# A change to a kernel

A Trainium2 kernel in Tile for eight cores. Each change is traced through the code before it is run; then its result is given, and at the end why.

## The inputs

From the reference program:

~~~python
kernel_name = 'mk_recurrent_d1_jaxref_r8_c731ec'
~~~

The reference program's inputs, by name, type and shape, before any split over the cores:

~~~text
L0_attn_inputs: bfloat16 [32, 256, 128]
L0_attn_Wq: bfloat16 [128, 64]
L0_attn_Wk: bfloat16 [128, 64]
L0_attn_Wg1: bfloat16 [128, 16]
L0_attn_Wg2: bfloat16 [16, 64]
L0_attn_Wv: bfloat16 [128, 128]
L0_attn_Wg: bfloat16 [128, 128]
L0_attn_bg: bfloat16 [128]
L0_attn_Wo: bfloat16 [128, 128]
L0_ffn_router_w: bfloat16 [8, 128]
L0_ffn_w1: bfloat16 [8, 128, 256]
L0_ffn_w2: bfloat16 [8, 256, 128]
~~~

## The kernel

This version passes the check below.

~~~python
import numpy as np
import ml_dtypes
from concourse import mybir, bass
from concourse.libnrt import PhysicalAddress
from concourse.replica_groups import logical_to_physical_core_id, get_dma_mask_from_physical
BF = mybir.dt.bfloat16
F32 = mybir.dt.float32
U32 = mybir.dt.uint32
A = mybir.AluOpType
AF = mybir.ActivationFunctionType
X = mybir.AxisListType.X
NE = 8
LN_EPS = 1e-5
GN_EPS = 1e-5
def input_shard_spec():
    return {"L0_attn_inputs": (("core_a", "core_b", "hbm"), None, None)}
def _constants():
    ident = np.eye(128, dtype=np.float32)
    rep = np.zeros((4, 4, 4, 4, 4, 4, 8), np.float32)
    for k in range(4):
        for h in range(4):
            for c in range(4):
                rep[k, h, c, c, k, h, :] = 1.0
    rep = np.tile(rep.reshape(64, 512), (2, 1))
    sel = np.zeros((4, 4, 8, 4, 8), np.float32)
    for h in range(4):
        sel[:, h, :, h, :] = np.eye(8, dtype=np.float32) - 0.125
    ctr = np.eye(128, dtype=np.float32) - 1.0 / 128
    rep = np.stack([rep * (np.arange(128) // 64 == s)[:, None] for s in range(2)], 1).reshape(128, 1024)
    full = np.concatenate([rep, sel.reshape(128, 32), ctr], axis=1)
    return ident.astype(ml_dtypes.bfloat16), full.astype(ml_dtypes.bfloat16)
ORDER = """
ms0:POOL wu0:PE wu1:PE ms1:POOL wu2:PE wu3:PE st0:DVE xTt0:PE xTt1:PE xTc0:ACT wu4:PE pv0:POOL st1:DVE ln0:ACT
pv:POOL wu5:PE xTc1:ACT rw1:PE wu6:PE pv1:POOL wu7:PE pk1:POOL nb0:DVE wg1:PE rw2:DVE ln1:ACT pk0:POOL
xnb0:DVE rw3:PE wu8:PE xna0:POOL rw4:DVE wu9:PE nb1:DVE wg2:DVE lg:PE xna1:ACT xnb1:DVE pq:POOL xnTt0:PE
r1:DVE coll:POOL wg3:PE wu10:PE r2:DVE xnTc0:ACT xnTt1:PE xnTc1:ACT wg4:DVE q0m:PE r3:DVE v0m:PE q0c:DVE
r4:ACT kg0:PE v0c:ACT H17:PE r5:DVE ab0:ACT v1m:PE d0s:DMA qk1m:PE e10:ACT v1c:DVE kvm1:PE qk1c:ACT kg1:PE
l10:ACT d1s:DMA Z1:PE ab1:DVE vc1:ACT gl0:DVE e11:ACT kv01:DVE Z0:PE l11:ACT gh0:ACT gl1:DVE kvm0:PE dv0:DMA
r6:PE go0:DVE gh1:ACT dk0:DMA r7:DVE gm01:PE vc0:ACT dq0:DMA go1:POOL tabS:ACT dk1:DMA sc01:DVE dv1:DMA
dwd:DMA kv00:DVE gm00:PE sz0:ACT dq1:DMA H12:PE sz1:ACT sc00:DVE gm02:PE kv03:POOL tab1:ACT gm13:PE kv02:DVE
gm03:PE sc02:DVE qs01:POOL G12:ACT sc03:DVE gm10:PE G17:ACT qs00:POOL H15:PE qs02:DVE H07:PE G15:ACT qs03:DVE
gm11:PE G07:ACT H00:PE kv10:POOL kv13:DVE dwb00:DMA kv12:DVE G00:ACT H14:PE dwb01:DMA sc13:DVE dwb11:DMA
kv11:POOL H02:PE G14:ACT dwb10:DMA sc10:DVE O0:PE qs13:POOL G02:ACT H03:PE sc11:DVE gm12:PE G03:ACT qs10:POOL
H05:PE W00:DVE sq0:ACT H10:PE W02:POOL qs11:DVE G05:ACT Y00:PE n00:DVE W07:DVE G10:ACT H13:PE n10:DVE sc12:DVE
Y07:PE oe0:ACT W03:POOL Y02:PE G13:ACT n20:DVE H04:PE W14a:DVE n30:DVE H06:PE qs12:DVE G04:ACT n40:DVE W05:DVE
O1:PE W15a:POOL G06:ACT n50:DVE Y03:PE W04:DVE n60:POOL H01:PE W10:DVE W17a:POOL sq1:ACT Y04:PE G01:ACT
n70:DVE n01:DVE H16:PE n80:POOL W06:DVE Y05:PE oe1:ACT n11:POOL gr0:POOL W01:DVE G16:ACT H11:PE n21:DVE Y06:PE
W17b:DVE W12:POOL G11:ACT n31:DVE Y01:PE og0:DVE n41:DVE W16a:DVE ot0:PE ye0:ACT n51:DVE W11:DVE Y10:PE
tab2:ACT oc0:DVE W14b:POOL Y16a:PE n61:DVE Y17b:PE W16b:DVE sp0:PE n71:DVE si0:ACT Y16b:PE W13:POOL n81:DVE
Y15a:PE se0:ACT gr1:DVE Y12:PE sg0:DVE Y17a:PE og1:DVE Y11:PE fin0:DVE ot1:PE W15b:POOL Y13:PE oc1:ACT Y14a:PE
send0:POOL sp1:PE si1a:ACT Y15b:PE sg1a:DVE Y14b:PE fin1a:DVE si1b:ACT send1a:POOL sg1b:DVE fin1b:DVE
send1:POOL
""".split()
def kernel(tc, ins, outs):
    nc = tc.nc
    out = outs[0] if isinstance(outs, (list, tuple)) else outs
    w = {k.replace("L0_attn_", "").replace("L0_ffn_", "f_"): v for k, v in ins.items()}
    c_id, c_rest = _constants()
    idram = nc.inline_tensor(c_id, name="ident")
    cdram = nc.inline_tensor(c_rest, name="consts")
    PE, V, S_, G, D = nc.tensor, nc.vector, nc.scalar, nc.gpsimd, nc.sync
    ENG = {"DVE": V, "POOL": G}
    with (
        tc.sbuf_pool(name="sb", bufs=1) as sb,
        tc.sbuf_pool(name="wk", bufs=2) as wk,
        tc.psum_pool(name="ps", bufs=1) as ps,
        tc.tile_pool(name="dr", bufs=1, space=bass.MemoryType.DRAM) as dr,
        tc.manual_schedule(),
    ):
        P = {}
        def bank(key, dt=F32, shape=(128, 512), tag="m", bufs=3):
            P[key] = ps.tile(list(shape), dt, name=tag, tag=tag, bufs=bufs)
            return P[key]
        def T(name, shape, dt=BF):
            return sb.tile(list(shape), dt, name=name)
        tord = lambda ap: ap.rearrange("q (p j) -> q j p", j=4)
        nat = lambda ap: ap.rearrange("q (j p) -> q j p", j=4)
        h8 = lambda t: t.rearrange("p j (h v) -> p (j h) v", v=8)
        b8 = lambda ap: ap.unsqueeze(2).to_broadcast([128, 8, 8])
        flat = lambda t: t.rearrange("p c t -> p (c t)")
        flat3 = lambda t: t.rearrange("d a b c -> d (a b c)")
        rows = lambda a: a.rearrange("(r c) t -> r (c t)", c=4)
        recv = [T(f"recv{i}", (128, 8, 512)) for i in range(2)]
        fin = [T(f"fin{i}", (128, 4, 128)) for i in range(2)]
        xt = T("xt", (128, 2, 4, 128))
        ident = T("ident", (128, 128))
        cst = T("cst", (128, 1184))
        rep = cst[:, 0:1024].rearrange("p (s c q) -> p s c q", s=2, c=4)
        sel = cst[:, 1024:1056]
        ctr = cst[:, 1056:1184]
        wkk = T("wkk", (128, 64))
        wv = T("wv", (128, 128))
        wq = T("wq", (128, 64))
        wg1 = T("wg1", (128, 16))
        wg2 = T("wg2", (16, 64))
        rw = T("rw", (8, 128))
        w1s = T("w1s", (128, NE, 256))
        w2s = T("w2s", (128, NE, 2, 128))
        wg = T("wg", (128, 128))
        bg = T("bg", (1, 128))
        wo = T("wo", (128, 128))
        ones = T("ones", (1, 128))
        warm = T("warm", (128, 512))
        wkr = T("wkr", (128, 2, 4, 4, 8))
        wvr = T("wvr", (128, 2, 4, 4, 8))
        wqkp = T("wqkp", (128, 2, 64))
        wvp = T("wvp", (128, 128))
        st = T("st", (128, 8, 6), F32)
        mv = T("mv", (128, 8, 2), F32)
        rstd = T("rstd", (128, 8), F32)
        nb = T("nb", (128, 8), F32)
        lnv = T("lnv", (128, 8), F32)
        xn = T("xn", (128, 2, 4, 128))
        xT = T("xT", (128, 2, 512))
        xnT = T("xnT", (128, 2, 512))
        rwT = T("rwT", (128, 8))
        rT = T("rT", (128, 2, 8))
        wg1T = T("wg1T", (16, 128))
        w12 = T("w12", (128, 64))
        ab = [T(f"ab{u}", (128, 256), F32) for u in range(2)]
        gl = [T(f"gl{u}", (128, 256), F32) for u in range(2)]
        gf = [T(f"gf{u}", (128, 256), F32) for u in range(2)]
        ghi = [T(f"ghi{u}", (128, 256)) for u in range(2)]
        glo = [T(f"glo{u}", (128, 256)) for u in range(2)]
        ls = T("ls", (128, 8, 8), F32)
        mx = T("mx", (128, 8, 8), F32)
        le = T("le", (128, 8, 8), F32)
        dd = T("dd", (128, 8), F32)
        wr = T("wr", (128, 2, 8, 4))
        wT = T("wT", (64, 128))
        wb = T("wb", (128, 2, 8, 512))
        vr = [T(f"vr{u}", (128, 4, 512)) for u in range(2)]
        kr = [T(f"kr{u}", (128, 4, 512)) for u in range(2)]
        qr = [T(f"qr{u}", (128, 4, 512)) for u in range(2)]
        qkv = T("qkv", (128, 4, 512))
        S = [T(f"S{u}", (128, 4, 512)) for u in range(2)]
        hb = {}
        sq = [T(f"sq{u}", (128, 4, 128), F32) for u in range(2)]
        sqa = T("sqa", (128, 64, 4), F32)
        sqb = T("sqb", (128, 64, 2), F32)
        gz = [T(f"gz{u}", (128, 4, 128)) for u in range(2)]
        gr = [T(f"gr{u}", (128, 4, 128)) for u in range(2)]
        og = [T(f"og{u}", (128, 4, 128)) for u in range(2)]
        ob = [T(f"ob{u}", (128, 4, 128)) for u in range(2)]
        se = T("se", (128, 4, 128))
        ogT = [T(f"ogT{u}", (128, 4, 128)) for u in range(2)]
        nv = [T(f"nv{u}", (128, 64), F32) for u in range(2)]
        nr = [T(f"nr{u}", (128, 64), F32) for u in range(2)]
        na = [T(f"na{u}", (128, 64), F32) for u in range(2)]
        npp = [T(f"np{u}", (128, 64), F32) for u in range(2)]
        ye = T("ye", (128, 4, 128), F32)
        g2 = [T(f"g2{u}", (128, 4, 128)) for u in range(2)]
        sg = [T(f"sg{u}", (128, 4, 128)) for u in range(2)]
        dq = [dr.tile([2, 128, 512], BF, name=f"dq{u}") for u in range(2)]
        wd = dr.tile([64, 128], BF, name="wd")
        xs = w["inputs"].rearrange("(u s) l d -> u (s l) d", u=2)
        for u in range(2):
            D.dma_start(out=xt[:, u], in_=xs[u].rearrange("(p j) d -> p j d", j=4))
        S_.dma_start(out=ident[:], in_=idram[:, :])
        S_.preload_act_table_set("natural_log_exp_and_others")
        G.dma_start(out=wkk[:], in_=w["Wk"][:, :])
        G.dma_start(out=wv[:], in_=w["Wv"][:, :])
        D.dma_start(out=cst[:], in_=cdram[:, :])
        D.dma_start(out=rw[:], in_=w["f_router_w"][:, :])
        D.dma_start(out=wg1[:], in_=w["Wg1"][:, :])
        D.dma_start(out=wg2[:], in_=w["Wg2"][:, :])
        D.dma_start(out=wq[:], in_=w["Wq"][:, :])
        D.dma_start(out=w1s[:], in_=w["f_w1"].rearrange("e d f -> d e f"))
        D.dma_start(out=wg[:], in_=w["Wg"][:, :])
        D.dma_start(out=bg[:], in_=w["bg"][:].unsqueeze(0))
        D.dma_start(out=wo[:], in_=w["Wo"][:, :])
        D.dma_start(out=w2s[:], in_=w["f_w2"].rearrange("e (p i) d -> p e i d", i=2))
        V.memset(ones[:], 1.0)
        V.memset(warm[:], 0.0)
        wp = [ps.tile([128, 2, 512], F32, name=f"wp{i}", tag="h", bufs=2) for i in range(1)]
        X_ = {}
        for i in range(11):
            X_[f"wu{i}"] = lambda e: PE.matmul(wp[0][:, 0], warm[:, 0:128], warm[:], start=True, stop=True)
        def step(*names):
            def deco(f):
                for n in names:
                    X_[n] = f
                return f
            return deco
        def transposes(key, src):
            tp = bank(key, BF, (128, 4, 128))
            for j in range(4):
                PE.transpose(tp[:, j], src[:, j], ident[:])
        def evac(e, dst, src, scale=1.0):
            if e == "ACT":
                S_.activation(dst, src, AF.Copy, scale=scale)
            elif scale == 1.0:
                V.tensor_copy(dst, src)
            else:
                V.tensor_scalar(dst, src, scale, None, A.mult)
        k4 = wkk[:].rearrange("d (h c k) -> d c k h", h=4, c=4)
        v4 = wv[:].rearrange("d (h c v) -> d c h v", h=4, c=4)
        for c in range(2):
            X_[f"pk{c}"] = lambda e, c=c: G.tensor_copy(wkr[:, c], k4[:, c].unsqueeze(3).to_broadcast([128, 4, 4, 8]))
            X_[f"pv{c}"] = lambda e, c=c: G.tensor_copy(wvr[:, c], v4[:, c].unsqueeze(1).to_broadcast([128, 4, 4, 8]))
        @step("pq")
        def _(e):
            for i, t in enumerate((wq, wkk)):
                G.tensor_copy(wqkp[:, i].rearrange("d (k s) -> d k s", k=4), t[:].rearrange("d (s k) -> d k s", k=4))
        @step("pv")
        def _(e):
            for h in range(4):
                G.tensor_copy(wvp[:, h * 32:h * 32 + 32].rearrange("d (v c) -> d v c", c=4), wv[:, h * 32:h * 32 + 32].rearrange("d (c v) -> d v c", c=4))
        for u in range(2):
            X_[f"xTt{u}"] = lambda e, u=u: transposes(f"xT{u}", xt[:, u])
            X_[f"xTc{u}"] = lambda e, u=u: evac(e, xT[:, u].rearrange("p (j t) -> p j t", j=4), P[f"xT{u}"][:])
            X_[f"xnTt{u}"] = lambda e, u=u: transposes(f"xnT{u}", xn[:, u])
            X_[f"xnTc{u}"] = lambda e, u=u: evac(e, xnT[:, u].rearrange("p (j t) -> p j t", j=4), P[f"xnT{u}"][:])
            def f_st(e, u=u):
                for j in range(4):
                    V.bn_stats(st[:, u * 4 + j], xt[:, u, j])
                for j in range(4):
                    V.bn_aggr(mv[:, u * 4 + j], st[:, u * 4 + j])
            X_[f"st{u}"] = f_st
            def f_ln(e, u=u):
                s4 = slice(u * 4, u * 4 + 4)
                S_.activation(lnv[:, s4], mv[:, s4, 1], AF.Ln, bias=LN_EPS)
                S_.activation(rstd[:, s4], lnv[:, s4], AF.Exp, scale=-0.5)
            X_[f"ln{u}"] = f_ln
            def f_nb(e, u=u):
                s2 = slice(u * 4 + 2, u * 4 + 4)
                V.scalar_tensor_tensor(nb[:, s2], mv[:, s2, 0], -1.0, rstd[:, s2], A.mult, A.mult)
            X_[f"nb{u}"] = f_nb
            def f_xna(e, u=u):
                for j in (0, 1):
                    k = u * 4 + j
                    V.tensor_scalar(xn[:, u, j], xt[:, u, j], mv[:, k, 0:1], rstd[:, k:k + 1], A.subtract, A.mult)
            X_[f"xna{u}"] = f_xna
            def f_xnb(e, u=u):
                for j in (2, 3):
                    k = u * 4 + j
                    if e == "ACT":
                        S_.activation(xn[:, u, j], xt[:, u, j], AF.Identity, bias=nb[:, k:k + 1], scale=rstd[:, k:k + 1])
                    else:
                        ENG[e].tensor_scalar(xn[:, u, j], xt[:, u, j], rstd[:, k:k + 1], nb[:, k:k + 1], A.mult, A.add)
            X_[f"xnb{u}"] = f_xnb
            def f_kg(e, u=u):
                kg = bank(f"kg{u}", F32, (128, 256))
                xsq = xnT[:, u].rearrange("d (j s p) -> d s j p", j=4, s=2)
                for s in range(2):
                    PE.matmul(kg[s * 64:(s + 1) * 64], w12[:], xsq[:, s], start=True, stop=True)
            X_[f"kg{u}"] = f_kg
            def f_ab(e, u=u):
                if e == "ACT":
                    S_.activation(ab[u][:], P[f"kg{u}"][:], AF.Abs)
                else:
                    V.tensor_scalar(ab[u][:].bitcast(U32), P[f"kg{u}"][:].bitcast(U32), 0x7FFFFFFF, None, A.bitwise_and)
            X_[f"ab{u}"] = f_ab
            X_[f"e1{u}"] = lambda e, u=u: S_.activation(ab[u][:], ab[u][:], AF.Exp, scale=-1.0)
            X_[f"l1{u}"] = lambda e, u=u: S_.activation(ab[u][:], ab[u][:], AF.Ln, bias=1.0)
            def f_gl(e, u=u):
                V.scalar_tensor_tensor(tord(gl[u][:]), nat(P[f"kg{u}"][:]), 0.0, nat(ab[u][:]), A.min, A.subtract)
                V.memset(gl[u][:, 0:1], -1e6)
            X_[f"gl{u}"] = f_gl
            def f_gh(e, u=u):
                S_.activation(ghi[u][:], gl[u][:], AF.Exp, scale=1.0 / 16)
                S_.activation(gf[u][:], gl[u][:], AF.Exp, scale=1.0 / 16)
            X_[f"gh{u}"] = f_gh
            X_[f"go{u}"] = lambda e, u=u: ENG[e].tensor_tensor(glo[u][:], gf[u][:], ghi[u][:], A.subtract)
        X_["rw1"] = lambda e: PE.transpose(bank("rw1", BF, (128, 8))[:], rw[:], ident[0:8, 0:8])
        X_["rw2"] = lambda e: V.tensor_copy(rwT[:], P["rw1"][:])
        X_["rw3"] = lambda e: PE.matmul(bank("rw3", F32, (128, 8))[:], ctr, rwT[:], start=True, stop=True)
        @step("rw4")
        def _(e):
            V.tensor_copy(rT[:, 0], P["rw3"][:])
            V.tensor_tensor(rT[:, 1], P["rw3"][:], rT[:, 0], A.subtract)
        X_["wg1"] = lambda e: PE.transpose(bank("wg1", BF, (16, 128))[:], wg1[:], ident[:])
        X_["wg2"] = lambda e: V.tensor_copy(wg1T[:], P["wg1"][:])
        X_["wg3"] = lambda e: PE.matmul(bank("wg3", F32, (128, 64))[:], wg1T[:], wg2[:], start=True, stop=True)
        X_["wg4"] = lambda e: V.tensor_copy(w12[:].rearrange("d (k s) -> d k s", k=4), P["wg3"][:].rearrange("d (s k) -> d k s", k=4))
        @step("lg")
        def _(e):
            lg = bank("lg", F32, (128, 8, 8), "y", 1)
            for u in range(2):
                for j in range(4):
                    for i in range(2):
                        PE.matmul(lg[:, u * 4 + j], xT[:, u, j * 128:(j + 1) * 128], rT[:, i], start=(u == 0 and j == 0 and i == 0), stop=(i == 1), skip_group_check=True)
        X_["r1"] = lambda e: V.tensor_tensor(ls[:], P["lg"][:], b8(rstd[:]), A.mult)
        @step("r2")
        def _(e):
            for k in range(8):
                V.max(mx[:, k], ls[:, k])
        @step("r3")
        def _(e):
            V.tensor_tensor(dd[:], mx[:, :, 1], mx[:, :, 0], A.subtract)
            V.tensor_tensor(le[:], ls[:], b8(mx[:, :, 0]), A.subtract)
        @step("r4")
        def _(e):
            S_.activation(dd[:], dd[:], AF.Exp)
            S_.activation(le[:], le[:], AF.Exp)
        @step("r5")
        def _(e):
            V.tensor_scalar(dd[:], dd[:], 1.0, None, A.add)
            V.tensor_tensor(ls[:], ls[:], b8(mx[:, :, 1]), A.is_ge)
            V.reciprocal(dd[:], dd[:])
            V.tensor_tensor(ls[:], ls[:], le[:], A.mult)
            V.tensor_tensor(wr[:].rearrange("p u e j -> p u j e"), ls[:].rearrange("p (u j) e -> p u j e", u=2),
                            b8(dd[:]).rearrange("p (u j) e -> p u j e", u=2), A.mult)
        X_["r6"] = lambda e: PE.transpose(bank("r6", BF, (64, 128))[:], wr[:].rearrange("p u e j -> p (u e j)"), ident[:])
        X_["r7"] = lambda e: V.tensor_copy(wT[:], P["r6"][:])
        X_["dwd"] = lambda e: D.dma_start(out=wd[:], in_=wT[:])
        for u in range(2):
            for i in range(2):
                X_[f"dwb{u}{i}"] = lambda e, u=u, i=i: D.dma_start(out=wb[:, u, i * 4:i * 4 + 4].rearrange("p e t -> p (e t)"),
                                                                  in_=wd[u * 32 + i * 16:u * 32 + i * 16 + 16].rearrange("r p -> (r p)").partition_broadcast(128))
        for c in range(4):
            def f_kvm(e, c=c):
                p = bank(f"kv{c}", F32, (128, 2, 512), "h", 2)
                PE.matmul(p[:, 1], flat3(wvr[:, c]), xnT[:, 0], start=True, stop=True)
                PE.matmul(p[:, 0], flat3(wkr[:, c]), xnT[:, 0], start=True, stop=True)
            X_[f"kvm{c}"] = f_kvm
            X_[f"vc{c}"] = lambda e, c=c: S_.activation(vr[0][:, c], P[f"kv{c}"][:, 1], AF.Copy, scale=0.5)
            X_[f"kv0{c}"] = lambda e, c=c: V.tensor_tensor(tord(kr[0][:, c]), nat(P[f"kv{c}"][:, 0]), nat(vr[0][:, c]), A.mult)
            for u in range(2):
                if u == 1 or c > 1:
                    X_[f"kv{u}{c}"] = lambda e, u=u, c=c: ENG[e].tensor_tensor(kr[u][:, c], kr[u][:, c], vr[u][:, c], A.mult)
        for u in range(2):
            cs = slice((2, 0)[u], 4)
            ts = slice(cs.start * 512, 2048)
            X_[f"q0m" if u == 0 else "qk1m"] = lambda e, u=u: PE.matmul(bank(f"qk{u}")[:], wqkp[:].rearrange("d i f -> d (i f)"), xnT[:, u], start=True, stop=True)
            X_[f"q0c" if u == 0 else "qk1c"] = lambda e, u=u: evac(e, tord(qkv[:, 2 * u]), nat(P[f"qk{u}"][:]))
            X_[f"v{u}m"] = lambda e, u=u: PE.matmul(bank(f"v{u}")[:], wvp[:], xnT[:, u], start=True, stop=True)
            X_[f"v{u}c"] = lambda e, u=u: evac(e, tord(qkv[:, 2 * u + 1]), nat(P[f"v{u}"][:]), 0.5)
            X_[f"d{u}s"] = lambda e, u=u: D.dma_start(out=dq[u][:].rearrange("i p t -> p i t"), in_=qkv[:, 2 * u:2 * u + 2])
            X_[f"dk{u}"] = lambda e, u=u, cs=cs, ts=ts: D.dma_start(out=flat(kr[u][:, cs]), in_=rows(dq[u][0, 64:128])[:, ts].unsqueeze(1).to_broadcast([16, 8, ts.stop - ts.start]))
            X_[f"dv{u}"] = lambda e, u=u, cs=cs, ts=ts: D.dma_start(out=flat(vr[u][:, cs]), in_=rows(dq[u][1])[:, ts].unsqueeze(0).to_broadcast([4, 32, ts.stop - ts.start]))
            X_[f"dq{u}"] = lambda e, u=u: D.dma_start(out=flat(qr[u][:]), in_=rows(dq[u][0, 0:64]).unsqueeze(1).to_broadcast([16, 8, 2048]))
        X_["tabS"] = lambda e: S_.preload_act_table_set("silu_and_others")
        X_["tab1"] = lambda e: S_.preload_act_table_set("gelu_and_others")
        X_["tab2"] = lambda e: S_.preload_act_table_set("silu_and_others")
        for u in range(2):
            for c in range(4):
                def f_gm(e, u=u, c=c):
                    gp = bank(f"g{u}{c}")
                    for s in range(2):
                        for i, t in enumerate((ghi, glo)):
                            PE.matmul(gp[:, s * 256:(s + 1) * 256], rep[:, s, c], t[u][:], start=(s == 0 and i == 0), stop=(i == 1), skip_group_check=True)
                X_[f"gm{u}{c}"] = f_gm
                X_[f"sc{u}{c}"] = lambda e, u=u, c=c: V.tensor_tensor_scan(S[u][:, c], P[f"g{u}{c}"][:], kr[u][:, c], 0.0, A.mult, A.add)
                X_[f"qs{u}{c}"] = lambda e, u=u, c=c: ENG[e].tensor_tensor(S[u][:, c], S[u][:, c], qr[u][:, c], A.mult)
            for x in range(NE):
                def f_H(e, u=u, x=x):
                    hp = bank(f"h{u}{x}", F32, (128, 2, 512), "h", 2)
                    for i in range(2):
                        PE.matmul(hp[:, i], w1s[:, x, i::2], xnT[:, u], start=True, stop=True)
                X_[f"H{u}{x}"] = f_H
                def f_G(e, u=u, x=x):
                    hb[u, x] = T(f"hb{u}{x}", (128, 2, 512))
                    S_.activation(hb[u, x][:], P[f"h{u}{x}"][:], AF.Gelu)
                X_[f"G{u}{x}"] = f_G
                parts = {"": (0, 4)} if u == 0 or x < 4 else {"a": (0, 2), "b": (2, 4)}
                for h, (j0, j1) in parts.items():
                    t = slice(j0 * 128, j1 * 128)
                    X_[f"W{u}{x}{h}"] = lambda e, u=u, x=x, t=t: ENG[e].tensor_tensor(
                        hb[u, x][:, :, t], hb[u, x][:, :, t], wb[:, u, x, t].unsqueeze(1).to_broadcast([128, 2, t.stop - t.start]), A.mult)
                    def f_Y(e, u=u, x=x, js=range(j0, j1)):
                        if x == 0:
                            bank(f"y{u}", F32, (128, 4, 128), "y", 1)
                        for i in range(2):
                            for j in js:
                                PE.matmul(P[f"y{u}"][:, j], hb[u, x][:, i, j * 128:(j + 1) * 128], w2s[:, x, i], start=(x == 0 and i == 0 and j == 0), stop=(i == 1), skip_group_check=True)
                    X_[f"Y{u}{x}{h}"] = f_Y
            def f_O(e, u=u):
                op = bank(f"o{u}", F32, (128, 4, 128))
                for j in range(4):
                    for c in range(4):
                        PE.matmul(op[:, j].rearrange("p (h c v) -> p c h v", h=4, c=4)[:, c], S[u][:, c, j::4], sel, start=(j == 0 and c == 0), stop=True, skip_group_check=True)
            X_[f"O{u}"] = f_O
            X_[f"sq{u}"] = lambda e, u=u: S_.activation(sq[u][:], P[f"o{u}"][:], AF.Square)
            def f_Z(e, u=u):
                zp = bank(f"z{u}", F32, (128, 4, 128))
                PE.matmul(zp[:], ones[:], bg[:].unsqueeze(1).to_broadcast([1, 4, 128]), start=True, stop=False, skip_group_check=True)
                for j in range(4):
                    PE.matmul(zp[:, j], xnT[:, u, j * 128:(j + 1) * 128], wg[:], start=False, stop=True, skip_group_check=True)
            X_[f"Z{u}"] = f_Z
            X_[f"sz{u}"] = lambda e, u=u: S_.activation(gz[u][:], P[f"z{u}"][:], AF.Silu)
            def f_n0(e, u=u):
                s = h8(sq[u])
                if e == "DVE":
                    V.tensor_reduce(nv[u][:], s, X, A.add)
                else:
                    G.tensor_tensor(sqa[:], s[:, :, 0:4], s[:, :, 4:8], A.add)
                    G.tensor_tensor(sqb[:], sqa[:, :, 0:2], sqa[:, :, 2:4], A.add)
                    G.tensor_tensor(nv[u][:], sqb[:, :, 0], sqb[:, :, 1], A.add)
            X_[f"n0{u}"] = f_n0
            f = 8 ** 0.5
            U = lambda t: t[:].bitcast(U32)
            X_[f"n1{u}"] = lambda e, u=u: ENG[e].tensor_scalar(nv[u][:], nv[u][:], 8 * GN_EPS, None, A.add)
            X_[f"n2{u}"] = lambda e, u=u: V.tensor_scalar(U(nr[u]), U(nv[u]), 1, 0xFFFFFFFF, A.logical_shift_right, A.bitwise_xor)
            X_[f"n3{u}"] = lambda e, u=u: V.tensor_scalar_add_int(U(nr[u]), U(nr[u]), 0x5F3759DF + 1)
            X_[f"n4{u}"] = lambda e, u=u: ENG[e].tensor_tensor(na[u][:], nr[u][:], nr[u][:], A.mult)
            X_[f"n5{u}"] = lambda e, u=u: ENG[e].tensor_tensor(na[u][:], na[u][:], nv[u][:], A.mult)
            X_[f"n6{u}"] = lambda e, u=u, f=f: ENG[e].tensor_scalar(npp[u][:], na[u][:], 0.375 * f, -1.25 * f, A.mult, A.add)
            X_[f"n7{u}"] = lambda e, u=u: ENG[e].tensor_tensor(npp[u][:], npp[u][:], na[u][:], A.mult)
            def f_n8(e, u=u, f=f):
                if e == "DVE":
                    V.scalar_tensor_tensor(nr[u][:], npp[u][:], 1.875 * f, nr[u][:], A.add, A.mult)
                else:
                    G.tensor_scalar(npp[u][:], npp[u][:], 1.875 * f, None, A.add)
                    G.tensor_tensor(nr[u][:], npp[u][:], nr[u][:], A.mult)
            X_[f"n8{u}"] = f_n8
            X_[f"gr{u}"] = lambda e, u=u: ENG[e].tensor_tensor(h8(gr[u]), h8(gz[u]), nr[u][:].unsqueeze(2).to_broadcast([128, 64, 8]), A.mult)
            X_[f"oe{u}"] = lambda e, u=u: S_.copy(ob[u][:], P[f"o{u}"][:])
            X_[f"og{u}"] = lambda e, u=u: ENG[e].tensor_tensor(og[u][:], ob[u][:], gr[u][:], A.mult)
            X_[f"ot{u}"] = lambda e, u=u: transposes(f"ot{u}", og[u])
            X_[f"oc{u}"] = lambda e, u=u: evac(e, ogT[u][:], P[f"ot{u}"][:])
            def f_sp(e, u=u):
                sp = bank(f"sp{u}", F32, (128, 4, 128))
                for j in range(4):
                    PE.matmul(sp[:, j], ogT[u][:, j], wo[:], start=(j == 0), stop=True, skip_group_check=True)
            X_[f"sp{u}"] = f_sp
        X_["ye0"] = lambda e: S_.copy(ye[:], P["y0"][:])
        X_["si0"] = lambda e: S_.activation(g2[0][:], ye[:], AF.Silu)
        X_["se0"] = lambda e: S_.copy(se[:], P["sp0"][:])
        X_["sg0"] = lambda e: ENG[e].tensor_tensor(sg[0][:], se[:], g2[0][:], A.mult)
        X_["fin0"] = lambda e: ENG[e].tensor_tensor(fin[0][:], sg[0][:], xt[:, 0], A.add)
        for i, x in enumerate("ab"):
            js = slice(2 * i, 2 * i + 2)
            X_[f"si1{x}"] = lambda e, js=js: S_.activation(g2[1][:, js], P["y1"][:, js], AF.Silu)
            X_[f"sg1{x}"] = lambda e, js=js: V.tensor_tensor(sg[1][:, js], P["sp1"][:, js], g2[1][:, js], A.mult)
            X_[f"fin1{x}"] = lambda e, js=js: V.tensor_tensor(fin[1][:, js], sg[1][:, js], xt[:, 1, js], A.add)
        X_["ms0"] = lambda e: G.memset(recv[0][:].bitcast(U32), 0)
        X_["ms1"] = lambda e: G.memset(recv[1][:].bitcast(U32), 0)
        orr = out.rearrange("(r u s) l d -> u r (s l d)", r=8, u=2)
        cc = None
        def send(n, u, js):
            src = fin[u][:, js].rearrange("p j d -> p (j d)")
            cols = slice(js.start * 128, js.stop * 128)
            for arm in tc.SwitchCoreId([mybir.EngineType.Pool]):
                rank = arm.logical % 8
                root = arm.logical - rank
                dphys = logical_to_physical_core_id(root, arm.node_id_4)
                if rank == 0:
                    if n == 0:
                        cc.wait_entry_barrier(synchronizes=[r[:] for r in recv])
                    tot = 0
                    for s in range(1, 8):
                        sphys = logical_to_physical_core_id(root + s, arm.node_id_4)
                        tot += bin(get_dma_mask_from_physical(sphys, dphys)).count("1")
                    cc.wait_inc(cc.sems[n], tot, acquire=[recv[u][:, :, cols]])
                else:
                    pa = PhysicalAddress.from_phys(dphys, node_id=arm.node_id_4)
                    cc.remote_dma(recv[u][:, rank, cols], src, remote_sem=cc.sems[n], pid=pa.pnc, routing_id=pa.rid,
                                  dma_engine_mask=get_dma_mask_from_physical(int(arm) % 128, dphys))
            D.dma_start(out=orr[u][0].rearrange("(p f) -> p f", p=128)[:, cols], in_=src)
            D.dma_start(out=orr[u][1:8].rearrange("r (p f) -> p r f", p=128)[:, :, cols], in_=recv[u][:, 1:8, cols])
        X_["send0"] = lambda e: send(0, 0, slice(0, 4))
        X_["send1a"] = lambda e: send(1, 1, slice(0, 2))
        X_["send1"] = lambda e: send(2, 1, slice(2, 4))
        names = [s.split(":") for s in ORDER]
        cut = [n for n, _ in names].index("coll")
        for n, e in names[:cut]:
            X_[n](e)
        with tc.collective(replica_groups=[list(range(8))], shared_outs=[r[:] for r in recv], sems=3) as cc:
            for n, e in names[cut + 1:]:
                X_[n](e)
~~~

## The check

Each version is built for the chip and then run in the instruction-level simulator with its race detector on. The run must end, and the outputs must be finite and agree with the reference within bounds. A version can fail by a data race, a semaphore race, a deadlock, NaN or inf, wrong values, a read of memory that it has not written, or a refusal by the build. The simulator fills memory that was never written with NaN and refuses most reads of bytes that still belong to an earlier tile. Tile gives a tile its slot at its first write; tiles of one tag take their slots in the order in which the code first writes them, while other ready work may be reordered; a deadlock over slots is found when the kernel is built.

## Change 1, to the kernel above

~~~diff
--- before.py
+++ after.py
@@ -30,26 +30,25 @@
     full = np.concatenate([rep, sel.reshape(128, 32), ctr], axis=1)
     return ident.astype(ml_dtypes.bfloat16), full.astype(ml_dtypes.bfloat16)
 ORDER = """
-ms0:POOL wu0:PE wu1:PE ms1:POOL wu2:PE wu3:PE st0:DVE xTt0:PE xTt1:PE xTc0:ACT wu4:PE pv0:POOL st1:DVE ln0:ACT
-pv:POOL wu5:PE xTc1:ACT rw1:PE wu6:PE pv1:POOL wu7:PE pk1:POOL nb0:DVE wg1:PE rw2:DVE ln1:ACT pk0:POOL
-xnb0:DVE rw3:PE wu8:PE xna0:POOL rw4:DVE wu9:PE nb1:DVE wg2:DVE lg:PE xna1:ACT xnb1:DVE pq:POOL xnTt0:PE
-r1:DVE coll:POOL wg3:PE wu10:PE r2:DVE xnTc0:ACT xnTt1:PE xnTc1:ACT wg4:DVE q0m:PE r3:DVE v0m:PE q0c:DVE
-r4:ACT kg0:PE v0c:ACT H17:PE r5:DVE ab0:ACT v1m:PE d0s:DMA qk1m:PE e10:ACT v1c:DVE kvm1:PE qk1c:ACT kg1:PE
-l10:ACT d1s:DMA Z1:PE ab1:DVE vc1:ACT gl0:DVE e11:ACT kv01:DVE Z0:PE l11:ACT gh0:ACT gl1:DVE kvm0:PE dv0:DMA
-r6:PE go0:DVE gh1:ACT dk0:DMA r7:DVE gm01:PE vc0:ACT dq0:DMA go1:POOL tabS:ACT dk1:DMA sc01:DVE dv1:DMA
-dwd:DMA kv00:DVE gm00:PE sz0:ACT dq1:DMA H12:PE sz1:ACT sc00:DVE gm02:PE kv03:POOL tab1:ACT gm13:PE kv02:DVE
-gm03:PE sc02:DVE qs01:POOL G12:ACT sc03:DVE gm10:PE G17:ACT qs00:POOL H15:PE qs02:DVE H07:PE G15:ACT qs03:DVE
-gm11:PE G07:ACT H00:PE kv10:POOL kv13:DVE dwb00:DMA kv12:DVE G00:ACT H14:PE dwb01:DMA sc13:DVE dwb11:DMA
-kv11:POOL H02:PE G14:ACT dwb10:DMA sc10:DVE O0:PE qs13:POOL G02:ACT H03:PE sc11:DVE gm12:PE G03:ACT qs10:POOL
-H05:PE W00:DVE sq0:ACT H10:PE W02:POOL qs11:DVE G05:ACT Y00:PE n00:DVE W07:DVE G10:ACT H13:PE n10:DVE sc12:DVE
-Y07:PE oe0:ACT W03:POOL Y02:PE G13:ACT n20:DVE H04:PE W14a:DVE n30:DVE H06:PE qs12:DVE G04:ACT n40:DVE W05:DVE
-O1:PE W15a:POOL G06:ACT n50:DVE Y03:PE W04:DVE n60:POOL H01:PE W10:DVE W17a:POOL sq1:ACT Y04:PE G01:ACT
-n70:DVE n01:DVE H16:PE n80:POOL W06:DVE Y05:PE oe1:ACT n11:POOL gr0:POOL W01:DVE G16:ACT H11:PE n21:DVE Y06:PE
-W17b:DVE W12:POOL G11:ACT n31:DVE Y01:PE og0:DVE n41:DVE W16a:DVE ot0:PE ye0:ACT n51:DVE W11:DVE Y10:PE
-tab2:ACT oc0:DVE W14b:POOL Y16a:PE n61:DVE Y17b:PE W16b:DVE sp0:PE n71:DVE si0:ACT Y16b:PE W13:POOL n81:DVE
-Y15a:PE se0:ACT gr1:DVE Y12:PE sg0:DVE Y17a:PE og1:DVE Y11:PE fin0:DVE ot1:PE W15b:POOL Y13:PE oc1:ACT Y14a:PE
-send0:POOL sp1:PE si1a:ACT Y15b:PE sg1a:DVE Y14b:PE fin1a:DVE si1b:ACT send1a:POOL sg1b:DVE fin1b:DVE
-send1:POOL
+ms1:POOL wu0:PE ms0:POOL st0:DVE xTt0:PE wu2:PE xTc0:ACT pk1:POOL xTt1:PE ln0:ACT pv1:POOL rw1:PE xTc1:ACT
+rw2:DVE nb0:DVE st1:DVE xna0:POOL wu7:PE xnb0:ACT rw3:PE wu1:PE wg1:PE pq:POOL wg2:DVE xnTt0:PE rw4:DVE
+ln1:ACT pv:POOL wg3:PE xnTc0:ACT wg4:DVE lg:PE nb1:DVE xna1:DVE pv0:POOL v0m:PE xnb1:POOL r1:DVE kg0:PE
+v0c:ACT q0m:PE ab0:DVE wu10:PE pk0:POOL q0c:ACT r2:DVE xnTt1:PE kvm0:PE e10:ACT d0s:DMA xnTc1:DVE kvm1:PE
+l10:ACT vc0:ACT gl0:DVE qk1m:PE v1m:PE qk1c:ACT r3:DVE kg1:PE v1c:DVE Z1:PE ab1:ACT r4:ACT kv00:DVE d1s:DMA
+e11:ACT H14:PE r5:DVE l11:ACT gh0:ACT dk0:DMA gl1:DVE dv0:DMA r6:PE vc1:ACT go0:DVE dq0:DMA gh1:ACT r7:DVE
+kv01:DVE gm01:PE dwd:DMA tab1:ACT go1:POOL gm00:PE sc01:DVE dv1:DMA dk1:DMA H17:PE sc00:DVE dq1:DMA th1:ACT
+Z0:PE G14:ACT kv02:POOL gm02:PE gz1:DVE G17:ACT H06:PE kv03:POOL sc02:DVE gm03:PE dwb00:DMA th0:ACT coll:POOL
+dwb01:DMA G06:ACT H10:PE sc03:DVE qs00:POOL dwb11:DMA gm10:PE G10:ACT dwb10:DMA H12:PE qs02:DVE qs01:POOL
+gz0:DVE H05:PE G12:ACT qs03:DVE gm11:PE kv11:DVE kv12:POOL G05:ACT H00:PE kv10:DVE sc11:DVE O0:PE G00:ACT
+kv13:POOL H07:PE sc10:DVE sq0:ACT gm12:PE qs11:POOL G07:ACT H04:PE n00:DVE H01:PE G04:ACT W00:POOL sc12:DVE
+gm13:PE G01:ACT H16:PE sc13:DVE H02:PE G16:ACT qs12:POOL Y00:PE n10:DVE qs10:DVE G02:ACT H13:PE qs13:DVE
+W01:POOL W07:DVE O1:PE G13:ACT n20:DVE W04:DVE H03:PE sq1:ACT H11:PE n30:DVE W14a:DVE G03:ACT Y07:PE n40:DVE
+W05:DVE n50:POOL Y04:PE n01:POOL n60:DVE oe0:ACT n70:DVE H15:PE W06:DVE G11:ACT Y01:PE n80:DVE W03:DVE
+gr0:POOL G15:ACT Y06:PE n11:DVE W02:DVE Y05:PE W12:POOL n21:DVE tab2:ACT og0:DVE Y03:PE n31:DVE W10:DVE ot0:PE
+Y02:PE n41:DVE oc0:ACT n51:DVE W11:DVE ye0:ACT sp0:PE n61:POOL W13:DVE Y10:PE n71:POOL si0:ACT n81:POOL
+W16a:DVE se0:ACT Y14a:PE W17a:DVE Y13:PE gr1:POOL oe1:ACT sg0:DVE Y11:PE fin0:DVE W15b:POOL Y12:PE og1:DVE
+W16b:DVE ot1:PE W15a:DVE Y17a:PE oc1:ACT send0:POOL W14b:DVE Y16a:PE W17b:POOL Y15a:PE Y15b:PE si1a:ACT sp1:PE
+Y14b:PE sg1a:DVE Y16b:PE Y17b:PE fin1a:DVE send1a:POOL si1b:ACT sg1b:DVE fin1b:DVE send1:POOL
 """.split()
 def kernel(tc, ins, outs):
     nc = tc.nc
@@ -138,6 +137,7 @@
         sq = [T(f"sq{u}", (128, 4, 128), F32) for u in range(2)]
         sqa = T("sqa", (128, 64, 4), F32)
         sqb = T("sqb", (128, 64, 2), F32)
+        th = [T(f"th{u}", (128, 4, 128)) for u in range(2)]
         gz = [T(f"gz{u}", (128, 4, 128)) for u in range(2)]
         gr = [T(f"gr{u}", (128, 4, 128)) for u in range(2)]
         og = [T(f"og{u}", (128, 4, 128)) for u in range(2)]
@@ -330,7 +330,6 @@
             X_[f"dk{u}"] = lambda e, u=u, cs=cs, ts=ts: D.dma_start(out=flat(kr[u][:, cs]), in_=rows(dq[u][0, 64:128])[:, ts].unsqueeze(1).to_broadcast([16, 8, ts.stop - ts.start]))
             X_[f"dv{u}"] = lambda e, u=u, cs=cs, ts=ts: D.dma_start(out=flat(vr[u][:, cs]), in_=rows(dq[u][1])[:, ts].unsqueeze(0).to_broadcast([4, 32, ts.stop - ts.start]))
             X_[f"dq{u}"] = lambda e, u=u: D.dma_start(out=flat(qr[u][:]), in_=rows(dq[u][0, 0:64]).unsqueeze(1).to_broadcast([16, 8, 2048]))
-        X_["tabS"] = lambda e: S_.preload_act_table_set("silu_and_others")
         X_["tab1"] = lambda e: S_.preload_act_table_set("gelu_and_others")
         X_["tab2"] = lambda e: S_.preload_act_table_set("silu_and_others")
         for u in range(2):
@@ -378,7 +377,8 @@
                 for j in range(4):
                     PE.matmul(zp[:, j], xnT[:, u, j * 128:(j + 1) * 128], wg[:], start=False, stop=True, skip_group_check=True)
             X_[f"Z{u}"] = f_Z
-            X_[f"sz{u}"] = lambda e, u=u: S_.activation(gz[u][:], P[f"z{u}"][:], AF.Silu)
+            X_[f"th{u}"] = lambda e, u=u: S_.activation(th[u][:], P[f"z{u}"][:], AF.Tanh, scale=0.5)
+            X_[f"gz{u}"] = lambda e, u=u: V.scalar_tensor_tensor(gz[u][:], th[u][:], 1.0, P[f"z{u}"][:], A.add, A.mult)
             def f_n0(e, u=u):
                 s = h8(sq[u])
                 if e == "DVE":
@@ -388,7 +388,7 @@
                     G.tensor_tensor(sqb[:], sqa[:, :, 0:2], sqa[:, :, 2:4], A.add)
                     G.tensor_tensor(nv[u][:], sqb[:, :, 0], sqb[:, :, 1], A.add)
             X_[f"n0{u}"] = f_n0
-            f = 8 ** 0.5
+            f = 8 ** 0.5 / 2
             U = lambda t: t[:].bitcast(U32)
             X_[f"n1{u}"] = lambda e, u=u: ENG[e].tensor_scalar(nv[u][:], nv[u][:], 8 * GN_EPS, None, A.add)
             X_[f"n2{u}"] = lambda e, u=u: V.tensor_scalar(U(nr[u]), U(nv[u]), 1, 0xFFFFFFFF, A.logical_shift_right, A.bitwise_xor)
~~~

### Trace

1. The diff, in order.
   - `ORDER` is rewritten: the order per engine, several engine choices, and the place of `coll`. It touches the PSUM tags `m` (3 slots), `h` (2 tiles of two banks) and `y` (1), which make 3+4+1 = 8 banks.
   - `th0`/`th1` are new bf16 (128,4,128) tiles, 1024 bytes per partition each.
   - Step `tabS` is removed.
   - `sz{u}` is replaced by `th{u}` (ACT) and `gz{u}` (DVE), both reading bank `z{u}`.
   - `f` is halved; it feeds `n6` and `n8`.

2. Names. `ORDER` no longer contains `tabS` or `sz`, and it contains `th0 th1 gz0 gz1`. All of H00-H17, their G steps, gm, sc, qs, kv00-kv13, the W and Y parts (14a/b to 17a/b), n00-n81, and all dk/dv/dq/dwb are present. Five warm-ups remain (0,2,7,1,10). No key is missing, and no consumer lost its producer step.

3. Arithmetic of the gate. `th = Tanh(0.5 z)` and `gz = (th+1)*z`, which is 2·silu(z). The factor `f = 8 ** 0.5 / 2` must cancel the 2. In `n6`, npp = 0.375f·a − 1.25f; `n7` multiplies by a; `n8` adds 1.875f and multiplies by nr. The result is linear in f, so nr halves and `gr = gz*nr` is unchanged. Both readers bind `f=f` as defaults, and nothing else reads f. Rounding th to bf16 near −1 gives an error of about 2^-9·|z|, of the order of the bf16 rounding on this path. Values hold.

4. Operands of `gz`. `V.scalar_tensor_tensor(gz[u][:], th[u][:], 1.0, P[f"z{u}"][:], ...)` has one SBUF and one PSUM tensor input. The Trainium skill's PSUM page allows VectorE at most one tensor input from PSUM, so this is legal. The output is bf16 in SBUF, so the narrow-PSUM-write rule does not apply. ACT and DVE both read bank z, but `gz` needs th's result, so the reads cannot overlap.

5. Is Tanh in the table set loaded by `tab1`? The skill names Tanh in two sets and does not list it for `gelu_and_others`. Its page on ScalarE says a back-end pass puts a load before every activation that needs one. A missing entry then costs time, not values. An engine-side fault is not shown by any printed line.

6. Tag `m`, walked in program order.
   - xT0 alone, freed by xTc0. xT1 and rw1: 2; both freed. rw3, wg1: 2; wg2 frees one; xnT0: 2; rw4 frees one; wg3: 2; both freed.
   - v0, kg0: 2; v0c frees v0; qk0: 2; q0c frees it; xnT1: 2; xnTc1 and gl0 free both.
   - qk1, v1: 2; qk1c; kg1: 2; v1c; Z1: 2 (kg1,z1); gl1 frees kg1; r6: 2; r7.
   - z1 with g01, g00: 3. sc01 and sc00 free two before Z0. Then z1,z0,g02: 3; gz1 and sc02 free two before gm03.
   - z0,g03; z0,g10; gz0 frees z0; g10,g11; sc11; g10,o0; sc10; o0,g12; sc12; o0,g13; sc13.
   - o0,o1: 2; oe0 frees o0; o1,ot0; oc0; o1,sp0; se0; oe1 frees o1; ot1; oc1; sp1.

   The maximum is 3, and each new tile finds a slot whose last reader stands earlier in the text. Program order is therefore a valid execution, and in-order queues cannot cycle here.

7. Tag `h`. wp is last written by wu10. Then kv0 takes the second slot and kv1 takes wp's. `vc0` and `kv00` finish kv0 before H14; `vc1` and `kv01` finish kv1 before H17. Later: G14 before H06, G17 before H10, G06 before H12, G10 before H05, G12 before H00, G05 before H07, G00 before H04, G07 before H01, G04 before H16, G01 before H02, G16 before H13, G02 before H03, G13 before H11, G03 before H15. There are never three.

8. Tag `y`. lg is read only by r1, before Y00. The y0 order is 00,07,04,01,06,05,03,02, each after its W; ye0 follows Y02, the eighth. Y10 is the first of y1 and comes after ye0. Of the Y steps only Y00 and Y10 carry `start`, and each is first in its group, so no later start clears the bits of the bank while its group is open.

9. Does `si1a` read before y1[:,0:2] is complete? It follows Y10, Y13, Y11, Y12 (full) and Y14a, Y17a, Y16a, Y15a, so it is complete. Y14b, Y16b and Y17b then write other columns of the same bank; Tile serializes a same-bank pair of two engines within one tensor. `si1b` follows Y15b, Y14b, Y16b, Y17b. Their W steps 15b, 16b, 14b, 17b precede them.

10. Producers under the new order.
    - `xnTt0` follows xna0 and xnb0; `nb0` follows ln0; `xnTt1` follows xna1 and xnb1.
    - `v0m` follows `pv`; `q0m` follows `pq`; kvm0 follows pv0 and pk0, kvm1 follows pv1 and pk1.
    - `kg0` follows wg4. d0s follows v0c and q0c; d1s follows qk1c and v1c.
    - kv02, kv03 follow dk0 and dv0; kv10-13 follow dk1 and dv1. Each sc follows its kv and gm; each qs follows its sc and dq.
    - O0 stands after qs00, qs02, qs01, qs03; O1 after qs11, qs12, qs10, qs13.
    - All dwb copies precede W00. og0 follows oe0 and gr0; gr1 follows n81 and gz1; og1 follows oe1 and gr1.

    No read precedes its write.

11. New engine choices. `xnb1:POOL` becomes `G.tensor_scalar` on SBUF xt with fp32 [128,1] scalars rstd and nb. No PSUM is involved, so the GpSimd ban is not met; pointer scalars on that engine are the one form not used there before, and the Trainium skill does not say they are refused. `xnb0:ACT` uses Identity with per-partition bias and scale, which ScalarE takes. `n01:POOL` takes the three-add branch on sq1, writing sqa and sqb before reading them; nothing else uses them. `n81:POOL` uses immediates. kv02, kv12, kv13, W00, W01, gr1 are SBUF only. `q0c` and `oc0` on ACT and `xnTc1` on DVE may read PSUM.

12. Activation tables and `coll`. The last Gelu, G15, stands before `tab2`, and si0 after it. `coll` now comes after th0, but ms0 and ms1 still precede it, and all sends stand inside the `with`. `cc.wait_entry_barrier` stays in send0, and semaphores 0, 1, 2 are still used once each in the same send order. What the collective does at entry is not printed; its order relative to the memsets and sends is unaltered.

13. Space. Adding the T tiles gives about 165,264 bytes per partition including the 2,048 of th, well below the roughly 208 KiB usable.

14. Weighing. Every slot, producer and bank order closes. The riskiest new access is the DVE read of `P[f"z{u}"]` with z held across `gm00` and `gm02`; it closes because sc01, sc00 and then gz1 free slots in time. The small residue is the pointer-scalar form on GpSimd and the Tanh table. The forecast is a pass.

Verdict before the run: it passes the check (chance of passing: 88 in 100).

### Result

The version passed the check.

## Why change 1 passed

A near version deadlocked:

~~~text
concourse.bass_interp.DeadlockException: Deadlock detected!
Tile h_346 (needed by I-347, InstMatmult from kernel.py::315) is waiting for a slot of tag 'h' (without tag= or offset=, a tile's tag is its name) of pool 'ps' (bufs=2); all of that tag's slots are held by h_340, wp0_220.
If the tiles on a line above must be live at the same time, raise bufs= for their tag or give some of them another tag.
Core 0, ins I-348, InstMatmult from kernel.py::316 deadlocked waiting for instruction I-347, InstMatmult from kernel.py::315 to start in instruction I-348
[cut]
~~~

From that version to this one:

~~~diff
--- before.py
+++ after.py
@@ -36,19 +36,18 @@
 v0c:ACT q0m:PE ab0:DVE wu10:PE pk0:POOL q0c:ACT r2:DVE xnTt1:PE kvm0:PE e10:ACT d0s:DMA xnTc1:DVE kvm1:PE
 l10:ACT vc0:ACT gl0:DVE qk1m:PE v1m:PE qk1c:ACT r3:DVE kg1:PE v1c:DVE Z1:PE ab1:ACT r4:ACT kv00:DVE d1s:DMA
-wu6:PE e11:ACT H14:PE r5:DVE l11:ACT gh0:ACT dk0:DMA wu4:PE gl1:DVE dv0:DMA r6:PE vc1:ACT go0:DVE dq0:DMA
-gh1:ACT r7:DVE kv01:DVE gm01:PE dwd:DMA tab1:ACT go1:POOL gm00:PE sc01:DVE dv1:DMA wu8:PE dk1:DMA H17:PE
-sc00:DVE dq1:DMA wu9:PE th1:ACT Z0:PE G14:ACT kv02:POOL gm02:PE gz1:DVE G17:ACT H06:PE kv03:POOL sc02:DVE
-gm03:PE dwb00:DMA th0:ACT coll:POOL dwb01:DMA G06:ACT H10:PE sc03:DVE qs00:POOL dwb11:DMA gm10:PE G10:ACT
-dwb10:DMA H12:PE qs02:DVE qs01:POOL gz0:DVE H05:PE G12:ACT qs03:DVE gm11:PE kv11:DVE kv12:POOL G05:ACT H00:PE
-kv10:DVE sc11:DVE O0:PE G00:ACT kv13:POOL H07:PE sc10:DVE sq0:ACT gm12:PE qs11:POOL G07:ACT H04:PE n00:DVE
-H01:PE G04:ACT W00:POOL sc12:DVE gm13:PE G01:ACT H16:PE sc13:DVE H02:PE G16:ACT qs12:POOL Y00:PE n10:DVE
-qs10:DVE G02:ACT H13:PE qs13:DVE W01:POOL W07:DVE O1:PE G13:ACT n20:DVE W04:DVE H03:PE sq1:ACT H11:PE n30:DVE
-W14a:DVE G03:ACT Y07:PE n40:DVE W05:DVE n50:POOL Y04:PE n01:POOL n60:DVE oe0:ACT n70:DVE H15:PE W06:DVE
-G11:ACT Y01:PE n80:DVE W03:DVE gr0:POOL G15:ACT Y06:PE n11:DVE W02:DVE Y05:PE W12:POOL n21:DVE tab2:ACT
-og0:DVE Y03:PE n31:DVE W10:DVE ot0:PE Y02:PE n41:DVE oc0:ACT n51:DVE W11:DVE ye0:ACT sp0:PE n61:POOL W13:DVE
-Y10:PE n71:POOL si0:ACT n81:POOL W16a:DVE se0:ACT Y14a:PE W17a:DVE Y13:PE gr1:POOL oe1:ACT sg0:DVE Y11:PE
-fin0:DVE W15b:POOL Y12:PE og1:DVE W16b:DVE ot1:PE W15a:DVE Y17a:PE oc1:ACT send0:POOL W14b:DVE Y16a:PE
-W17b:POOL Y15a:PE Y15b:PE si1a:ACT sp1:PE Y14b:PE sg1a:DVE Y16b:PE Y17b:PE fin1a:DVE wu3:PE send1a:POOL
-si1b:ACT wu5:PE sg1b:DVE fin1b:DVE send1:POOL
+e11:ACT H14:PE r5:DVE l11:ACT gh0:ACT dk0:DMA gl1:DVE dv0:DMA r6:PE vc1:ACT go0:DVE dq0:DMA gh1:ACT r7:DVE
+kv01:DVE gm01:PE dwd:DMA tab1:ACT go1:POOL gm00:PE sc01:DVE dv1:DMA dk1:DMA H17:PE sc00:DVE dq1:DMA th1:ACT
+Z0:PE G14:ACT kv02:POOL gm02:PE gz1:DVE G17:ACT H06:PE kv03:POOL sc02:DVE gm03:PE dwb00:DMA th0:ACT coll:POOL
+dwb01:DMA G06:ACT H10:PE sc03:DVE qs00:POOL dwb11:DMA gm10:PE G10:ACT dwb10:DMA H12:PE qs02:DVE qs01:POOL
+gz0:DVE H05:PE G12:ACT qs03:DVE gm11:PE kv11:DVE kv12:POOL G05:ACT H00:PE kv10:DVE sc11:DVE O0:PE G00:ACT
+kv13:POOL H07:PE sc10:DVE sq0:ACT gm12:PE qs11:POOL G07:ACT H04:PE n00:DVE H01:PE G04:ACT W00:POOL sc12:DVE
+gm13:PE G01:ACT H16:PE sc13:DVE H02:PE G16:ACT qs12:POOL Y00:PE n10:DVE qs10:DVE G02:ACT H13:PE qs13:DVE
+W01:POOL W07:DVE O1:PE G13:ACT n20:DVE W04:DVE H03:PE sq1:ACT H11:PE n30:DVE W14a:DVE G03:ACT Y07:PE n40:DVE
+W05:DVE n50:POOL Y04:PE n01:POOL n60:DVE oe0:ACT n70:DVE H15:PE W06:DVE G11:ACT Y01:PE n80:DVE W03:DVE
+gr0:POOL G15:ACT Y06:PE n11:DVE W02:DVE Y05:PE W12:POOL n21:DVE tab2:ACT og0:DVE Y03:PE n31:DVE W10:DVE ot0:PE
+Y02:PE n41:DVE oc0:ACT n51:DVE W11:DVE ye0:ACT sp0:PE n61:POOL W13:DVE Y10:PE n71:POOL si0:ACT n81:POOL
+W16a:DVE se0:ACT Y14a:PE W17a:DVE Y13:PE gr1:POOL oe1:ACT sg0:DVE Y11:PE fin0:DVE W15b:POOL Y12:PE og1:DVE
+W16b:DVE ot1:PE W15a:DVE Y17a:PE oc1:ACT send0:POOL W14b:DVE Y16a:PE W17b:POOL Y15a:PE Y15b:PE si1a:ACT sp1:PE
+Y14b:PE sg1a:DVE Y16b:PE Y17b:PE fin1a:DVE send1a:POOL si1b:ACT sg1b:DVE fin1b:DVE send1:POOL
 """.split()
 def kernel(tc, ins, outs):
~~~

The fragile place is tag `h`, with `bufs=2`, while the warm-up tile `wp` is still live. In this version `wu10:PE` is the last write of `wp`, and it stands before `kvm0:PE` and `kvm1:PE`. So `wp` can be released: `kv0` takes the free slot and `kv1` the slot of `wp`.

The near version keeps `wu6`, `wu4`, `wu8`, `wu9`, `wu3` and `wu5` after `kvm1`. The message says `h_346`, needed by I-347, waits while `h_340` and `wp0_220` hold both slots. Only `f_kvm` writes a tile of tag `h` from two consecutive matmul lines, 315 and 316, and in `ORDER` the first tiles of the tag are `wp`, `kv0` and `kv1`. So `h_346` is `kv1` and `h_340` is `kv0`.

`wp` could be released only after warm-ups queued on PE behind `kvm1`. `kv0` needs `kv00:DVE`, which follows `v1c:DVE`, and `v1c` needs `v1m:PE`, also behind `kvm1`. Neither slot can come free.

The rule comes from the message: a tile waits for a slot while live tiles hold all of them. That a further write keeps `wp` live fits the message and the diff, which only removes warm-ups.

In the original kernel `wu10:PE` likewise precedes the first other use of the tag after it, `H17:PE`.

The trace in hindsight. The forecast was right. Step 7 decided it: `wp` is "last written by wu10" and `kv1` takes its slot, the very condition the near version breaks. The count of five warm-ups in step 2 supports it. The walk of tag `m` peaks at 3, and the tile sum recounts to 165,264 bytes. The pass settles, for build and simulator, two doubts left open: pointer scalars in `xnb1:POOL` and Tanh after `tab1`. It settles nothing about the chip there. Step 12 left the collective's entry unseen; only the outcome with `coll` moved is now known.

To carry over. When a change reorders a hand-written schedule, find the last write or read of every tile in a small slot tag, warm-up tiles included, and check that neither it nor anything it waits for stands on an in-order queue behind the first write of the tile that needs that slot.
